# A change to a kernel

A Trainium2 kernel in raw Bass. Each change is traced through the code before it is run; then its result is given, and at the end why.

## The inputs

The reference program's inputs, by name, type and shape:

~~~text
x: float32 [6250, 256]
src: int32 [200000]
dst: int32 [200000]
edge_attr_128: float32 [200000, 128]
L0_gnn_W_edge: float32 [128, 256]
L0_gnn_b_edge: float32 [256]
L0_gnn_W1: float32 [256, 256]
L0_gnn_b1: float32 [256]
L0_gnn_W2: float32 [256, 256]
L0_gnn_b2: float32 [256]
L0_gnn_eps: float32 []
L0_gnn_gamma: float32 [256]
L0_gnn_beta: float32 [256]
L1_gnn_W: float32 [4, 256, 64]
L1_gnn_att: float32 [4, 128]
~~~

## The kernel

This version passes the check below. Parts that the changes do not touch are left out, as marked.

~~~python
from contextlib import ExitStack
import concourse.bass as bass
from concourse import mybir
ALU = mybir.AluOpType
ACT = mybir.ActivationFunctionType
AX = mybir.AxisListType
F32 = mybir.dt.float32
BF16 = mybir.dt.bfloat16
I32 = mybir.dt.int32
P = 128
NODES = 6250
EDGES = 200000
D = 256
HALF = D // P
EDGE_D = 128
HEADS = 4
HEAD_D = D // HEADS
J = 8
GROUP = P * J
GROUPS = -(-EDGES // GROUP)
EPAD = GROUPS * GROUP
RING = 4
ROUNDS = GROUPS // RING
PAIRS = J // 2
WIN = 128
ROW = D + HEADS
CHUNK = 448
CHUNKS = -(-NODES // CHUNK)
NPAD = CHUNK * CHUNKS
TAIL = NODES - CHUNK * (CHUNKS - 1)
TILES = 4
SUB = CHUNK // TILES
STEPS = CHUNKS // 2
ACC_W = NPAD + WIN
LINE = EPAD // P
BN_EPS = 1e-5
LN_EPS = 1e-5
SLOPE = 0.01
NEG = -1000.0
FAR = -1e30
TINY = 1e-37
FLOOR = -80.0
ES_LIMIT = 19.0
NEG_NEAR = -40.0
PARTS = 3
LAG = 3
WEIGHT_LOADS = 6
def build(nc, t):
    with ExitStack() as ctx:
        def sb(name, shape, dt=F32):
            return ctx.enter_context(nc.sbuf_tensor(name, shape, dt))
        def sem(name):
            return ctx.enter_context(nc.semaphore(name))
        def dram(name, shape, dt=F32):
            return nc.dram_tensor(name, shape, dt).ap()
# ... lines 56 to 61 left out
        acc = sb("acc", [P, HALF, ACC_W])
        node_x = sb("node_x", [P, HALF, NPAD])
        rows = sb("rows", [P, RING, J, ROW])
        edge_room = sb("edge_room", [P, ACC_W])
        edge_in = edge_room[:, 0:RING * GROUP].rearrange("p (r n) -> p r n", r=RING)
        den = edge_room[0:HEADS, :]
        onehot = sb("onehot", [P, 3, J, WIN])
# ... lines 69 to 103 left out
        mv = sb("mv", [P, HALF, 2])
# ... lines 105 to 122 left out
        early = node_x[:, :, :].rearrange("p k n -> p (k n)")
# ... lines 124 to 134 left out
        def halves(ap):
            return ap.rearrange("p (k n) -> p k n", k=HALF)
        def carve(room):
            used = [0]
            def take(*shape):
                size = 1
                for n in shape:
                    size *= n
                ap = room[:, used[0]:used[0] + size]
                used[0] += size
                names = "abc"[:len(shape)]
                sizes = dict(zip(names, shape))
                return ap.rearrange(f"p ({' '.join(names)}) -> p {' '.join(names)}", **sizes) if len(shape) > 1 else ap
            return take
# ... lines 149 to 166 left out
        out_c = onehot[:, 2, :, :].rearrange("p j n -> p (j n)").rearrange("p (s c) -> p s c", s=TILES)
        flat = acc[:, :, :].rearrange("p k n -> p (k n)")
        def acc_line(n):
            return flat[:, n * LINE * HEADS:(n + 1) * LINE * HEADS]
        def line_dst(n):
            return spare[:, n * LINE:(n + 1) * LINE].bitcast(I32)
# ... lines 173 to 179 left out
        def score_rows(n):
            return spare[:, n * J * HEADS:(n + 1) * J * HEADS]
        psum = ctx.enter_context(nc.psum_tensor("psum", [P, 8, 512], F32))
        banks = [psum[:, n, :] for n in range(8)]
# ... lines 184 to 213 left out
        def two(name):
            return [sem(f"{name}{b}_") for b in range(2)]
# ... lines 216 to 223 left out
        l_tail, top_ready, top_turned, top_one, top_all, mode_ready = (
            sem(f"l_{x}") for x in ("tail", "top", "topT", "top1", "topA", "mode"))
        tabs_out = sem("tabs_out")
        s_idx = [sem(f"s_idx{u}") for u in range(2)]
        s_rows = [sem(f"s_rows{u}") for u in range(2)]
        s_score = sem("s_score")
        s_stored = [sem(f"s_stored{u}") for u in range(2)]
        m_in = sem("m_in")
        m_pen = sem("m_pen")
        m_last, m_lastT, m_carry, m_carryT = (sem(f"m_{x}") for x in ("last", "lastT", "carry", "carryT"))
        m_done = sem("m_done")
        m_out = sem("m_out")
        f_copied, f_den, f_turn, f_mv, f_std, f_r, f_nrm, f_out, f_xt, f_half = (
            sem(f"f_{x}") for x in ("copied", "den", "turn", "mv", "std", "r", "nrm", "out", "xt", "half"))
        block = ctx.enter_context(nc.Block())
        def rounds(eng, body, finish_nodes=None, ends=0, begun=False, peeled=0):
            def until(lo, hi):
                with eng.Fori(lo, hi) as n:
                    for u in range(RING):
                        body(n + 1, u, (n + 1) * RING + u)
            def end(n):
                return eng.value_load(node_ends[0:1, ends, bass.ds(n, 1)], min_val=0, max_val=ROUNDS - 1)
            if not begun:
                for u in range(RING):
                    body(0, u, u)
            if finish_nodes is None:
                until(0, ROUNDS - 1 - peeled)
                for n in range(ROUNDS - peeled, ROUNDS):
                    for u in range(RING):
                        body(n, u, n * RING + u)
                return
            chunks = eng.value_load(node_ends[0:1, ends, CHUNKS + 1:CHUNKS + 2], min_val=0, max_val=CHUNKS - 1)
            with eng.If(chunks > 0):
                with eng.Fori(0, chunks) as c:
                    lo, hi = end(c), end(c + 1)
                    with eng.If(hi > lo):
                        until(lo, hi)
                    finish_nodes(c, hi * RING + RING - 1)
            lo = end(chunks)
            with eng.If(lo < ROUNDS - 1):
                until(lo, ROUNDS - 1)
            return chunks
        def last_nodes(eng, finish_nodes, c0):
            with eng.If(c0 < CHUNKS - 1):
                with eng.Fori(c0, CHUNKS - 1) as c:
                    finish_nodes(c, GROUPS)
            finish_nodes(CHUNKS - 1, GROUPS)
        def filled(g):
            return -(-(EDGES - (GROUPS - 1) * GROUP) // J) if isinstance(g, int) and g == GROUPS - 1 else P
        def last_outputs(eng, first_part, rest, last, c0):
            with eng.If(c0 < CHUNKS - 1):
                with eng.Fori(c0, CHUNKS - 1) as c:
                    rest(c)
                    first_part(c + 1)
            last(CHUNKS - 1)
        def first_round(i):
            return isinstance(i, int) and i == 0
        def pass_loads(sp, L, layer, fast=False):
            again = int(layer == 1 and not fast)
            def load_ends(i, u, g):
                of_padding = isinstance(g, int) and g == GROUPS
                base = 0 if of_padding else sp.value_load(plan[0:1, 0, bass.ds(g, 1)], min_val=0, max_val=NODES)
                if not (first_round(i) and g < 2):
                    sp.wait_ge(L.spread_hot, g - 1)
                    sp.sem_inc(passed, 1)
                sp.dma_start(dst_t[:, u % 2, :], t["dst_jp"][g].to_broadcast([P, GROUP])).then_inc(L.dst_in[u % 2], 16)
                if not first_round(i):
                    sp.wait_ge(L.edge_done, g - RING + 1)
                sp.sem_inc(passed, 1)
                sp.dma_start(ed_win[:, u, :], ed_parts[bass.ds(base, WIN), :]).then_inc(L.ed_in[u], 16)
            def load_nodes(c, done):
                sp.wait_ge(a_pe1, HALF * c)
                sp.sem_inc(passed, 1)
                sp.dma_start(x_in[0], t["x_t"][:, :, bass.ds(c * CHUNK, CHUNK)]).then_inc(a_in, 16)
            def body(i, u, g):
# ... lines 299 to 309 left out
                else:
                    if not first_round(i):
                        sp.wait_ge(L.group_done, g - RING + 1)
                    sp.dma_start(expo[:, u, :], expo_tab[g]).then_inc(L.edge_in[u], 16)
            rounds(sp, body)
# ... lines 315 to 318 left out
            if layer == 1:
                lo = (CHUNKS - 1) * CHUNK
                sp.wait_ge(f_half, 1)
                sp.dma_start(t["out"][lo + 2 * SUB:lo + 3 * SUB, :], out_c[0:SUB, 2, :]).then_inc(f_out, 16)
                sp.dma_start(t["out"][lo + 3 * SUB:NODES, :], out_c[0:TAIL - 3 * SUB, 3, :]).then_inc(f_out, 16)
        def gather(L, table, width, u, count=P):
            for j in range(J):
                nc.gpsimd.indirect_dma_start(
                    rows[0:count, u, j, 0:width], None, table,
                    bass.IndirectOffsetOnAxis(ap=idx[0:count, u, j:j + 1], axis=0)).then_inc(L.rows_in[u], 16)
        def pass_gathers(pool, L, layer, begun=False):
            table, width = (t["x"], D) if layer == 0 else (z_tab, ROW)
            again = int(layer == 1 and not begun)
            def body(i, u, g):
                if not first_round(i):
                    pool.wait_ge(L.group_done, g - RING + 1)
                    pool.sem_inc(passed, 1)
                pool.wait_ge(L.idx_in[u], 16 * (i + again) + 16)
                if not first_round(i):
                    pool.sem_inc(passed, 1)
                gather(L, table, width, u, filled(g))
            rounds(pool, body, begun=begun, peeled=1)
        def turn(pe, L, dst_sem):
            pe.sem_inc(passed, 1)
            for k in range(HALF):
                last = pe.transpose(turn_ps[:, k * WIN:(k + 1) * WIN], agg_sb[:, k * P:(k + 1) * P],
                                    ident[:, :])
            if L is layer1:
                last = pe.transpose(turn_ps[0:HEADS, HALF * WIN:(HALF + 1) * WIN], agg_sb[:, D:ROW],
                                    ident[:, :])
            last.then_inc(dst_sem, 1)
        def mlp_pe(pe, group_done):
            def finish_nodes(c, done):
                pe.wait_ge(w1x_ready, 1)
                pe.wait_ge(a_in, 16 * c + 16)
                pe.wait_ge(a_act2, c)
                for m in range(HALF):
                    for k in range(HALF):
                        pe.matmul(banks[6 + m][:, 0:CHUNK], w1x[:, k, m * P:(m + 1) * P], x_in[0][:, k, :],
                                  start=(k == 0), stop=False)
                pe.wait_ge(group_done, done)
                for m in range(HALF):
                    for k in range(HALF):
# ... lines 362 to 372 left out
        def mlp_act(act, bank1, bank2):
            def finish_nodes(c, done):
                act.wait_ge(const_in, 16 * WEIGHT_LOADS)
                for k in range(HALF):
                    act.wait_ge(a_pe1, 2 * c + k + 1)
                    act.activation(x_in[1][:, k, :], banks[bank1 + k][:, 0:CHUNK], ACT.Relu,
                                   bias=cols[:, 0, k:k + 1]).then_inc(a_act1, 1)
                act.wait_ge(a_pe2, c + 1)
                for k in range(HALF):
                    ins = act.activation(node_x[:, k, bass.ds(c * CHUNK, CHUNK)], banks[bank2 + k][:, 0:CHUNK],
                                         ACT.Identity, bias=cols[:, 1, k:k + 1])
                ins.then_inc(a_act2, 1)
            return finish_nodes
        def mlp_dve(dve, variant):
            prev = dve.alloc_register(f"prev_chunk{variant}")
            def statistics(c, n):
                for k in range(HALF):
                    dve.bn_stats(stats[:, k, bass.ds(c, 1), :].rearrange("p a s -> p (a s)"),
                                 node_x[:, k, bass.ds(c * CHUNK, n)])
            def finish_nodes(c, done):
                if isinstance(c, int):
                    dve.wait_ge(a_act2, c)
                    statistics(c - 1, CHUNK)
                    dve.wait_ge(a_act2, c + 1)
                    statistics(c, TAIL)
                else:
                    with dve.If(c > 0):
                        dve.wait_ge(a_act2, c)
                        dve.sem_inc(passed, 1)
                        dve.reg_mov(prev, c - 1)
                        statistics(dve.snap(prev, min_val=0, max_val=CHUNKS - 2), CHUNK)
            return finish_nodes
        def finish_nodes_pe(pe):
            def turn_tiles(x, out):
                for s in range(TILES):
                    for k in range(HALF):
                        last = pe.transpose(psum[0:SUB, out + s // 2, (s % 2) * D + k * P:(s % 2) * D + (k + 1) * P],
                                            x[:, k, s * SUB:(s + 1) * SUB], ident[:, :])
                    if out == 2 and s % 2 == 1:
                        last.then_inc(f_turn, 1)
                if out == 6:
                    last.then_inc(f_xt, 1)
            def turn_dens(x):
                pe.sem_inc(passed, 1)
                for s in range(TILES):
                    last = pe.transpose(turn_ps[0:SUB, s * HEADS:(s + 1) * HEADS], x[:, s * SUB:(s + 1) * SUB],
                                        ident[0:HEADS, 0:HEADS])
                last.then_inc(f_den, 1)
            def x_part(c):
                pe.wait_ge(f_copied, 3 * c + 1)
                pe.wait_ge(f_mv, c)
                turn_tiles(x_c, 6)
            def rest(c):
                pe.wait_ge(f_copied, 3 * c + 2)
                turn_dens(den_c)
                pe.wait_ge(f_copied, 3 * c + 3)
                turn_tiles(sums_c, 2)
                pe.wait_ge(f_den, 2 * c + 2)
            def last(c):
                pe.wait_ge(layer1.group_done, GROUPS)
                at = slice(c * CHUNK, (c + 1) * CHUNK)
                turn_dens(den[:, at])
                turn_tiles(acc[:, :, at], 2)
            return x_part, rest, last
        def finish_nodes_act(act, group_done):
            def x_part(c):
                act.wait_ge(f_turn, 2 * c)
                act.copy(x_c, node_x[:, :, bass.ds(c * CHUNK, CHUNK)]).then_inc(f_copied, 1)
            def deviation(c):
                act.activation(table_in[:, 0:1], ln_eps[:, :], ACT.Sqrt)
                act.wait_ge(f_mv, c + 1)
                act.activation(fin_s[0:SUB, :], fin_mv[0:SUB, :, 1], ACT.Sqrt, bias=ln_eps[0:SUB, :]).then_inc(f_std, 1)
                act.wait_ge(f_r, c + 1)
            def scale(tiles):
                for s in tiles:
                    ins = act.activation(out_c[0:SUB, s, :], out_c[0:SUB, s, :], ACT.Identity,
                                         bias=fin_m[0:SUB, s:s + 1], scale=fin_r[0:SUB, s:s + 1])
                ins.then_inc(f_nrm, 1)
            def store(c, tiles):
                act.wait_ge(f_nrm, c + 1)
                act.sem_inc(passed, 1)
                act.dma_start(t["out"][bass.ds(c * CHUNK, tiles * SUB), :].rearrange("(s p) c -> p s c", s=tiles),
                              out_c[0:SUB, 0:tiles, :]).then_inc(f_out, 16)
            def rest(c, done=GROUPS):
                at = bass.ds(c * CHUNK, CHUNK)
                act.wait_ge(group_done, done)
                act.copy(den_c, den[:, at]).then_inc(f_copied, 1)
                act.copy(sums_c, acc[:, :, at]).then_inc(f_copied, 1)
                deviation(c)
                scale(range(TILES))
                act.activation(table_in[:, 1:2], ln_eps[:, :], ACT.Exp)
                store(c, TILES)
            def last(c):
                deviation(c)
                scale(range(2))
                store(c, 2)
            return x_part, rest, last
        def finish_nodes_dve(dve):
            def x_part(c):
                at = c if isinstance(c, int) else bass.ds(c, 1)
                here = ln_mv[0:SUB, c, :, :] if isinstance(c, int) else ln_mv[0:SUB, at, :, :].rearrange(
                    "p c s q -> p (c s) q")
                dve.tensor_copy(fin_ln[0:SUB], here)
                dve.drain()
                dve.wait_ge(f_xt, c + 1)
                for s in range(TILES):
                    x = psum[0:SUB, 6 + s // 2, (s % 2) * D:(s % 2 + 1) * D]
                    dve.tensor_scalar(x, x, fin_ln[0:SUB, s, 0:1], fin_ln[0:SUB, s, 1:2], ALU.subtract, ALU.mult)
            def normalise(c):
                dve.wait_ge(f_den, 2 * c + 1)
                dve.tensor_scalar(fin_den[0:SUB], turn_ps[0:SUB, 0:TILES * HEADS].rearrange("p (s h) -> p s h", s=TILES),
                                  TINY, None, ALU.max)
                dve.drain()
                dve.reciprocal(fin_den[0:SUB], fin_den[0:SUB])
                dve.drain().then_inc(f_den, 1)
                dve.wait_ge(f_out, 16 * c)
                pair = lambda ap, h: ap[:, 2 * h:2 * h + 2]
                for h in range(2):
                    dve.wait_ge(f_turn, 2 * c + h + 1)
                    dve.tensor_tensor(pair(out_c[0:SUB], h).rearrange("p s (h f) -> p (s h) f", h=HEADS),
                                      psum[0:SUB, 2 + h, :].rearrange("p (s f) -> p s f", f=HEAD_D),
                                      pair(fin_den[0:SUB], h).rearrange("p s h -> p (s h)").unsqueeze(2).to_broadcast(
                                          [SUB, 2 * HEADS, HEAD_D]), ALU.mult)
                dve.drain()
                dve.tensor_tensor(out_c[0:SUB], out_c[0:SUB],
                                  psum[0:SUB, 6:8, :].rearrange("p b (s c) -> p (b s) c", s=2), ALU.add)
                dve.drain()
                for s in range(TILES):
                    dve.bn_stats(fin_stats[0:SUB, s, :], out_c[0:SUB, s, :])
                dve.drain()
                for s in range(TILES):
                    dve.bn_aggr(fin_mv[0:SUB, s, :], fin_stats[0:SUB, s, :])
                dve.drain().then_inc(f_mv, 1)
                dve.wait_ge(f_std, c + 1)
                dve.reciprocal(fin_r[0:SUB, :], fin_s[0:SUB, :])
                dve.drain()
                dve.scalar_tensor_tensor(fin_m[0:SUB, :], fin_mv[0:SUB, :, 0], -1.0, fin_r[0:SUB, :],
                                         ALU.mult, ALU.mult)
                dve.drain().then_inc(f_r, 1)
            def last(c):
                normalise(c)
                for s in range(2, TILES):
                    dve.tensor_scalar(out_c[0:SUB, s, :], out_c[0:SUB, s, :], fin_r[0:SUB, s:s + 1],
                                      fin_m[0:SUB, s:s + 1], ALU.mult, ALU.add)
                dve.drain().then_inc(f_half, 1)
            return x_part, normalise, last
        def pass_matmuls(pe, L, layer, fast=False):
            if layer == 1:
                x_part, rest, last_part = finish_nodes_pe(pe)
                def finish_nodes(c, done):
                    x_part(c)
                    rest(c)
# ... lines 525 to 528 left out
            def edge_products(i, u, g, pairs):
                for q in pairs:
                    if q == 0:
                        pe.wait_ge(L.edge_in[u], 16 * i + 16)
                    if not (first_round(i) and g == 0):
                        pe.wait_ge(L.summed, PAIRS * (g - 1) + q + 1)
                    for h in range(2):
                        j = 2 * q + h
                        out = banks[q][:, h * D:(h + 1) * D]
                        last = pe.matmul(out, edge_in[:, u, j * P:(j + 1) * P], w_edge[:, :], start=True, stop=True)
                    last.then_inc(L.edge_done, 1)
            def spread_ed(i, u, g):
                pe.wait_ge(L.spread_hot, g + 1)
                pe.wait_ge(L.ed_in[u % RING], 16 * (i + u // RING) + 16)
                for j in range(J):
                    last = pe.matmul(banks[0][:, j * PARTS * HEADS:(j + 1) * PARTS * HEADS],
                                     hot_t[:, j * P:(j + 1) * P], ed_win[:, u % RING, :], start=True, stop=True)
                last.then_inc(L.edge_done, 1)
            def sum_window(hot, u, dst_sem):
                for j in range(J):
                    last = pe.matmul(agg_ps[0:WIN, 0:width], onehot[:, hot, j, :], rows[:, u, j, 0:width],
                                     start=(j == 0), stop=(j == J - 1))
                last.then_inc(dst_sem, 1)
            def sum_first(u, g):
                pe.wait_ge(L.onehot_ready, g + 1)
                pe.wait_ge(L.msg_ready, msgs * (g + 1))
                sum_window(u % 2, u, L.agg_ready)
            def turn_first(g, at_start):
                pe.wait_ge(L.agg_copied, g + 1)
                if not at_start:
                    pe.wait_ge(L.group_done, g)
                turn(pe, L, L.turned)
            def extras(u, g):
                windows = pe.value_load(plan[0:1, 1, bass.ds(g, 1)], min_val=1, max_val=CHUNKS * 8)
                before = pe.value_load(plan[0:1, 2, bass.ds(g, 1)], min_val=0, max_val=1 << 20)
                with pe.If(windows > 1):
                    with pe.Fori(1, windows) as k:
                        pe.wait_ge(L.x_onehot, before + k)
                        sum_window(2, u, L.x_agg)
                        pe.wait_ge(L.x_copied, before + k)
                        turn(pe, L, L.x_turned)
            def body(i, u, g):
                n = g if first_round(i) else RING
                if layer == 0:
                    edge_products(i, u, g, range(PAIRS - 1))
                if n >= 2 and not fast:
                    extras((u - 2) % RING, g - 2)
                if n >= 1:
                    sum_first((u - 1) % RING, g - 1)
                if layer == 0:
                    edge_products(i, u, g, range(PAIRS - 1, PAIRS))
                if n >= 1:
                    turn_first(g - 1, n == 1)
                if fast and layer == 1:
                    spread_ed(i, u + 1, g + 1)
            if fast and layer == 1:
                spread_ed(0, 0, 0)
            c0 = rounds(pe, body, finish_nodes if fast else None, ends=1)
            if not fast:
                extras(RING - 2, GROUPS - 2)
            if layer == 1:
                x_part(c0 if fast else 0)
            sum_first(RING - 1, GROUPS - 1)
            turn_first(GROUPS - 1, False)
            if not fast:
                extras(RING - 1, GROUPS - 1)
            if layer == 1:
                last_outputs(pe, x_part, rest, last_part, c0 if fast else 0)
            else:
                last_nodes(pe, finish_nodes, 0)
        def pass_act(act, L, layer, fast=False):
            width = D if layer == 0 else ROW
            def copy_window(dst_sem):
                act.copy(agg_sb[:, 0:width], agg_ps[0:WIN, 0:width]).then_inc(dst_sem, 1)
            def copy_first(g, at_start):
                act.wait_ge(L.agg_ready, g + 1)
                if not at_start:
                    act.wait_ge(L.group_done, g)
                copy_window(L.agg_copied)
            def extras(g):
                windows = act.value_load(plan[0:1, 1, bass.ds(g, 1)], min_val=1, max_val=CHUNKS * 8)
                before = act.value_load(plan[0:1, 2, bass.ds(g, 1)], min_val=0, max_val=1 << 20)
                with act.If(windows > 1):
                    with act.Fori(1, windows) as k:
                        act.wait_ge(L.x_agg, before + k)
                        copy_window(L.x_copied)
            def body(i, u, g):
                start = first_round(i) and g == 0
                if layer == 0:
                    for q in range(PAIRS):
# ... lines 619 to 621 left out
                        pair = rows[:, u, 2 * q:2 * q + 2, 0:D]
                        act.activation(pair, pair, ACT.Relu).then_inc(L.msg_ready, 1)
                else:
                    if fast:
                        act.wait_ge(L.scored, g + 1)
                    else:
                        act.wait_ge(L.edge_in[u], 16 * i + 16)
                        act.wait_ge(L.rows_in[u], 16 * J * (i + 2))
                    ins = act.activation(rows[:, u, :, D:ROW], expo[:, u, :].rearrange("p (j h) -> p j h", j=J),
                                         ACT.Exp)
                    if fast:
                        ins = act.activation(expo_ps, expo[:, u, :], ACT.Exp)
                    ins.then_inc(L.summed, 1)
                    if not start:
                        copy_first(g - 1, first_round(i) and g == 1)
                if not start and not fast:
                    extras(g - 1)
            if layer == 1:
                x_part, rest, last_part = finish_nodes_act(act, L.group_done)
                def finish_nodes(c, done):
                    x_part(c)
                    rest(c, done)
            else:
                finish_nodes = mlp_act(act, 6, 6)
            c0 = rounds(act, body, finish_nodes if fast else None, ends=1)
            if layer == 1:
                x_part(c0 if fast else 0)
            copy_first(GROUPS - 1, False)
            if not fast:
                extras(GROUPS - 1)
            if layer == 1:
                last_outputs(act, x_part, rest, last_part, c0 if fast else 0)
            else:
                last_nodes(act, finish_nodes, 0)
        def pass_vector(dve, L, layer, fast=False):
            window_base = dve.alloc_register(f"window_base{layer}{fast}")
            def score_edges(i, u, g):
                js = lambda ap: ap.rearrange("p (j h) -> p j h", j=J)
                parts = banks[0][:, 0:J * PARTS * HEADS].rearrange("p (j q h) -> p j h q", j=J, q=PARTS)
                dve.wait_ge(L.edge_done, g + 1)
                dve.tensor_reduce(js(score[:, 2, :]), parts, AX.X, ALU.add)
                dve.drain()
# ... lines 664 to 669 left out
                dve.tensor_scalar(score[:, 2, :], lrelu[:, 0, :], 0.0, NEG_NEAR, ALU.is_equal, ALU.mult)
                dve.tensor_tensor(score[:, 0, :], lrelu[:, 0, :], lrelu[:, 1, :], ALU.subtract)
                dve.drain()
                dve.tensor_tensor(expo[:, u, :], score[:, 0, :], score[:, 2, :], ALU.add).then_inc(L.scored, 1)
            def add_window(base):
                at = bass.ds(base, WIN)
                last = dve.tensor_tensor(acc[:, :, at], acc[:, :, at],
                                         turn_ps[:, 0:HALF * WIN].rearrange("p (k n) -> p k n", k=HALF), ALU.add)
                if layer == 1:
                    last = dve.tensor_tensor(den[:, at], den[:, at],
                                             turn_ps[0:HEADS, HALF * WIN:(HALF + 1) * WIN], ALU.add)
                return last
            def make_hot_t(i, u, g):
                dve.wait_ge(L.dst_in[u % 2], 32 * i + 16 * (u // 2) + 16)
                if not (isinstance(g, int) and g == 0):
                    dve.wait_ge(L.edge_done, g)
                for q in range(4):
                    part = slice(q * GROUP // 4, (q + 1) * GROUP // 4)
                    last = dve.tensor_scalar(hot_t[:, part], dst_t[:, u % 2, part], node_at[:, bass.ds(g, 1)], None,
                                             ALU.is_equal)
                last.then_inc(L.spread_hot, 1)
            def finish(u, g):
                base = dve.value_load(plan[0:1, 0, bass.ds(g, 1)], min_val=0, max_val=NODES)
                if fast:
                    dve.wait_ge(L.turned, g + 1)
                    add_window(base)
                    dve.drain().then_inc(L.group_done, 1)
                    return
                windows = dve.value_load(plan[0:1, 1, bass.ds(g, 1)], min_val=1, max_val=CHUNKS * 8)
                before = dve.value_load(plan[0:1, 2, bass.ds(g, 1)], min_val=0, max_val=1 << 20)
                dve.wait_ge(L.turned, g + 1)
                add_window(base)
                with dve.If(windows > 1):
                    dve.tensor_copy(off_here[:, :], offsets(g))
                    with dve.Fori(1, windows) as k:
                        dve.drain()
                        dve.tensor_scalar(off_here[:, :], off_here[:, :], float(WIN), None, ALU.subtract)
                        dve.drain()
# ... lines 708 to 710 left out
                        add_window(dve.snap(window_base, min_val=0, max_val=NODES))
                dve.drain().then_inc(L.group_done, 1)
            def offsets(g):
                return dst_off[:, bass.ds(g, 1), :].rearrange("p g j -> p (g j)")
            def make_onehot(hot, off, dst_sem):
                dve.tensor_tensor(onehot[:, hot, :, :], off.unsqueeze(2).to_broadcast([P, J, WIN]),
                                  iota[:, :].unsqueeze(1).to_broadcast([P, J, WIN]), ALU.is_equal).then_inc(dst_sem, 1)
            def make_onehot_psum(hot, off):
                dve.tensor_tensor(onehot[:, hot, :, :], off.unsqueeze(2).to_broadcast([P, J, WIN]),
                                  iota_ps.unsqueeze(1).to_broadcast([P, J, WIN]),
                                  ALU.is_equal).then_inc(L.onehot_ready, 1)
            def body(i, u, g):
                if fast:
# ... lines 724 to 726 left out
                if layer == 0:
                    dve.wait_ge(L.rows_in[u], 16 * J * (i + 1))
                    def add_bias(q):
                        pair = rows[:, u, 2 * q:2 * q + 2, 0:D]
                        dve.tensor_tensor(pair, pair, b_edge[:, :].unsqueeze(1).to_broadcast([P, 2, D]), ALU.add)
                    def add_edges(q):
                        dve.wait_ge(L.edge_done, PAIRS * g + q + 1)
                        pair = rows[:, u, 2 * q:2 * q + 2, 0:D]
                        dve.tensor_tensor(pair, pair, banks[q][:, :].rearrange("p (j d) -> p j d", j=2),
                                          ALU.add).then_inc(L.summed, 1)
                    add_bias(0)
                    add_bias(1)
# ... lines 739 to 746 left out
                else:
# ... lines 748 to 750 left out
                    for q in range(2):
# ... lines 752 to 757 left out
                        dve.tensor_tensor(z, z, w.unsqueeze(3).to_broadcast([P, J // 2, HEADS, HEAD_D]),
                                          ALU.mult).then_inc(L.msg_ready, 1)
                if fast and layer == 1:
                    make_hot_t(i, u + 1, g + 1)
# ... lines 762 to 767 left out
                def finish_nodes(c, done):
                    x_part(c)
                    normalise(c)
# ... lines 771 to 780 left out
        def single0_loads(sp):
            def load_nodes(c, at):
                sp.wait_ge(a_sum, c)
                sp.sem_inc(passed, 1)
                sp.dma_start(x_in[0], t["x_t"][:, :, bass.ds(c * CHUNK, CHUNK)]).then_inc(a_in, 16)
            def body(i, u, g):
                if first_round(i):
                    return
                sp.wait_ge(layer0.rows_in[u], 16 * J * i)
                sp.dma_start(idx[:, u, :], t["src_idx"][g]).then_inc(layer0.idx_in[u], 16)
                sp.wait_ge(half_done, 2 * (g - RING) + 2)
                sp.dma_start(edge_in[:, u, :], t["edge_t"][g]).then_inc(layer0.edge_in[u], 16)
            c0 = rounds(sp, body, load_nodes)
            last_nodes(sp, load_nodes, c0)
        def single0_gathers(pool):
            def body(i, u, g):
                pool.wait_ge(half_done, 2 * (g - RING) + 5)
                pool.sem_inc(passed, 1)
                pool.wait_ge(layer0.idx_in[u], 16 * i + 16)
                pool.sem_inc(passed, 1)
                gather(layer0, t["x"], D, u, filled(g))
            rounds(pool, body, begun=True, peeled=1)
        def single0_matmuls(pe):
            def edge_products(i, u, g, b):
                if b == 0:
                    pe.wait_ge(layer0.edge_in[u], 16 * i + 16)
                if not (first_round(i) and g == 0):
                    pe.wait_ge(added, 2 * g + b - 1)
                for q in range(2):
                    bank = banks[2 * b + q]
                    pe.matmul(bank[:, 0:2 * D], ones_bf[:, :], bias_rhs[:, :], start=True, stop=False)
                    for h in range(2):
                        j = 4 * b + 2 * q + h
                        last = pe.matmul(bank[:, h * D:(h + 1) * D], edge_in[:, u, j * P:(j + 1) * P], w_edge[:, :],
                                         start=False, stop=(h == 1))
                return last
            def sum_half(u, g, b, early):
                if b == 0:
                    pe.wait_ge(layer0.onehot_ready, g + 1)
                    if not early:
                        pe.wait_ge(layer0.agg_copied, g - 1)
                pe.wait_ge(layer0.msg_ready, 2 * g + b + 1)
                for j in range(4 * b, 4 * b + 4):
                    last = pe.matmul(banks[4 + u % 2][:, 0:D], onehot[:, u % 2, j, :], rows[:, u, j, 0:D],
                                     start=(j == 0), stop=(j == J - 1))
                return last
            def turn_window(u, g, early):
                pe.wait_ge(layer0.agg_copied, g + 1)
                if not early:
                    pe.wait_ge(layer0.group_done, g - 1)
                for k in range(HALF):
                    last = pe.transpose(banks[6 + u % 2][:, k * WIN:(k + 1) * WIN], agg_sb[:, k * P:(k + 1) * P],
                                        ident[:, :])
                return last
            def body(i, u, g):
                n = g if first_round(i) else GROUPS
                if n >= 3:
                    turn_window((u - 3) % RING, g - 3, n < 5)
                if n >= 2:
                    sum_half((u - 2) % RING, g - 2, 1, n < 4)
                edge_products(i, u, g, 0).then_inc(half_done, 1)
                if n >= 1:
                    sum_half((u - 1) % RING, g - 1, 0, n < 3)
                edge_products(i, u, g, 1).then_inc(half_done, 1)
            def first_product(c):
                pe.wait_ge(a_sum, c + 1)
                for m in range(HALF):
                    for k in range(HALF):
                        last = pe.matmul(banks[2 + m][:, 0:CHUNK], w1[:, k, m * P:(m + 1) * P],
                                         acc[:, k, bass.ds(c * CHUNK, CHUNK)], start=(k == 0), stop=(k == HALF - 1))
                    last.then_inc(a_pe1, 1)
            def second_product(c):
                pe.wait_ge(a_act1, 2 * c + 2)
                for m in range(HALF):
                    for k in range(HALF):
                        last = pe.matmul(banks[m][:, 0:CHUNK], w2[:, k, m * P:(m + 1) * P], x_in[1][:, k, :],
                                         start=(k == 0), stop=(k == HALF - 1))
                    last.then_inc(a_pe2, 1)
            def finish_nodes(c, at):
                pe.wait_ge(added, 2 * at + 1)
                with pe.If(c > 0):
                    second_product(c - 1)
                pe.wait_ge(added, 2 * at + 2)
                first_product(c)
                pe.wait_ge(a_act2, c + 1)
                pe.wait_ge(a_act1, 2 * c + 2)
            def finish_last(c, at):
                first_product(c)
                pe.wait_ge(a_act2, c + 1)
                second_product(c)
# ... lines 871 to 874 left out
            turn_window(u(GROUPS - 3), GROUPS - 3, False)
            sum_half(u(GROUPS - 2), GROUPS - 2, 1, False).then_inc(half_done, 1)
            sum_half(u(GROUPS - 1), GROUPS - 1, 0, False).then_inc(half_done, 1)
            turn_window(u(GROUPS - 2), GROUPS - 2, False).then_inc(half_done, 1)
            sum_half(u(GROUPS - 1), GROUPS - 1, 1, False).then_inc(half_done, 1)
            turn_window(u(GROUPS - 1), GROUPS - 1, False).then_inc(half_done, 1)
            pe.wait_ge(added, 2 * GROUPS)
            with pe.If(c0 > 0):
                second_product(c0 - 1)
            last_nodes(pe, finish_last, c0)
        def single0_act(act):
            def relu(u, g, b):
                act.wait_ge(added, 2 * g + b + 1)
                half = rows[:, u, 4 * b:4 * b + 4, 0:D]
                act.activation(half, half, ACT.Relu).then_inc(layer0.msg_ready, 1)
            def copy_window(u, g, halves):
                act.wait_ge(half_done, halves)
                act.copy(agg_sb[:, 0:D], banks[4 + u % 2][:, 0:D]).then_inc(layer0.agg_copied, 1)
            def body(i, u, g):
                relu(u, g, 0)
                if not (first_round(i) and g < 2):
                    copy_window((u - 2) % RING, g - 2, 2 * g + 1)
                relu(u, g, 1)
            def first_relu(c):
                for k in range(HALF):
                    act.wait_ge(a_pe1, 2 * c + k + 1)
                    act.activation(x_in[1][:, k, :], banks[2 + k][:, 0:CHUNK], ACT.Relu,
                                   bias=cols[:, 0, k:k + 1]).then_inc(a_act1, 1)
            before = act.alloc_register("chunk_before")
            def second_bias(c):
                for k in range(HALF):
                    act.wait_ge(a_pe2, 2 * c + k + 2)
                    ins = act.activation(node_x[:, k, bass.ds(c * CHUNK, CHUNK)], banks[k][:, 0:CHUNK],
                                         ACT.Identity, bias=cols[:, 1, k:k + 1])
                ins.then_inc(a_act2, 1)
            def finish_nodes(c, at):
                with act.If(c > 0):
                    act.reg_mov(before, c - 1)
                    second_bias(act.snap(before, min_val=0, max_val=CHUNKS - 2))
                first_relu(c)
            def finish_last(c, at):
                first_relu(c)
                second_bias(c)
# ... lines 918 to 927 left out
        def single0_vector(dve):
            def step():
                dve.drain()
            def add_edges(i, u, g, b):
                dve.wait_ge(half_done, 2 * g + b + 1)
                half = rows[:, u, 4 * b:4 * b + 4, 0:D]
                dve.tensor_tensor(half, half, psum[:, 2 * b:2 * b + 2, :].rearrange("p b (j d) -> p (b j) d", j=2),
                                  ALU.add).then_inc(added, 1)
            def make_onehot(u, g):
                n = J
                here = dst_off[:, bass.ds(g, 1), 0:n].rearrange("p g j -> p (g j)")
                dve.tensor_tensor(onehot[:, u % 2, 0:n, :], here.unsqueeze(2).to_broadcast([P, n, WIN]),
                                  iota_turn[(u + 1) % 2].unsqueeze(1).to_broadcast([P, n, WIN]),
                                  ALU.is_equal).then_inc(layer0.onehot_ready, 1)
            def add_window(u, g, halves):
                base = dve.value_load(plan[0:1, 0, bass.ds(g, 1)], min_val=0, max_val=NODES)
                at = bass.ds(base, WIN)
                dve.wait_ge(half_done, halves)
                dve.tensor_tensor(acc[:, :, at], acc[:, :, at],
                                  banks[6 + u % 2][:, 0:HALF * WIN].rearrange("p (k n) -> p k n", k=HALF), ALU.add)
                dve.drain().then_inc(layer0.group_done, 1)
            def body(i, u, g):
                dve.wait_ge(layer0.rows_in[u], 16 * J * (i + 1))
                add_edges(i, u, g, 0)
                make_onehot(u, g)
                if not (first_round(i) and g < 3):
                    add_window((u - 3) % RING, g - 3, 2 * g + 1)
                add_edges(i, u, g, 1)
            prev = dve.alloc_register("prev_chunk_single")
            def add_nodes(c):
                chunk = acc[:, :, bass.ds(c * CHUNK, CHUNK)]
                dve.wait_ge(a_in, 16 * c + 16)
                dve.scalar_tensor_tensor(chunk, x_in[0], eps1[:, 0:1], chunk, ALU.mult, ALU.add).then_inc(a_sum, 1)
            def statistics(c, n):
                for k in range(HALF):
                    dve.bn_stats(stats[:, k, bass.ds(c, 1), :].rearrange("p a s -> p (a s)"),
                                 node_x[:, k, bass.ds(c * CHUNK, n)])
            def earlier_statistics(c, back):
                with dve.If(c > back - 1):
                    dve.wait_ge(a_act2, c + 2 - back)
                    dve.sem_inc(passed, 1)
                    dve.reg_mov(prev, c - back)
                    statistics(dve.snap(prev, min_val=0, max_val=CHUNKS - 2), CHUNK)
            def finish_nodes(c, at):
                add_nodes(c)
                earlier_statistics(c, 2)
            def finish_last(c, at):
                add_nodes(c)
                if isinstance(c, int):
                    dve.wait_ge(a_act2, c + 1)
                    statistics(c - 1, CHUNK)
                else:
                    earlier_statistics(c, 1)
# ... lines 981 to 991 left out
        def nodes(c):
            return slice(c * CHUNK, (c + 1) * CHUNK)
# ... lines 994 to 1022 left out
            def load_x(c):
                if c >= 4:
                    sp.wait_ge(l_res, c - 3)
                sp.sem_inc(passed, 1)
                sp.dma_start(buf_x[c % 4], t["x_t"][:, :, nodes(c)]).then_inc(l_in[c % 4], 16)
            def table_rows(tab, c):
                return tab[nodes(c), :].rearrange("(s p) c -> p s c", s=TILES)
# ... lines 1030 to 1161 left out
            def turn_nodes(c):
                pe.wait_ge(l_res, c + 1)
                if c >= 2:
                    pe.wait_ge(l_stat, c - 1)
                for s in range(TILES):
                    at = slice(c * CHUNK + s * SUB, c * CHUNK + (s + 1) * SUB)
                    for k in range(HALF):
                        last = pe.transpose(psum[0:SUB, 6 * (c % 2) + s // 2, (s % 2) * D + k * P:(s % 2) * D + (k + 1) * P],
                                            node_x[:, k, at], ident[:, :])
                last.then_inc(l_turn, 1)
            def project(c):
                for s in range(TILES):
                    at = slice(c * CHUNK + s * SUB, c * CHUNK + (s + 1) * SUB)
                    if c >= 1:
                        pe.wait_ge(l_zc, TILES * (c - 1) + s + 1)
                    for k in range(HALF):
                        last = pe.matmul(psum[0:SUB, 2 + s, 0:D + 2 * HEADS], node_x[:, k, at], wz[:, k, :],
                                         start=(k == 0), stop=(k == 1))
                    last.then_inc(l_z, 1)
# ... lines 1181 to 1217 left out
            def batch_norm(c):
                if c >= 2:
                    act.wait_ge(l_res, c - 1)
                for k in range(HALF):
                    ins = act.activation(buf_r[c % 2][:, k, :], node_x[:, k, nodes(c)], ACT.Relu,
                                         bias=bn_shift[:, k:k + 1], scale=bn_scale[:, k:k + 1])
                ins.then_inc(l_bn, 1)
            def deviation(c):
                act.wait_ge(l_stat, c + 1)
                act.activation(ln_std[0:SUB, c % 2, :], ln_mv[0:SUB, c, :, 1], ACT.Sqrt,
                               bias=ln_eps[0:SUB, :]).then_inc(l_std, 1)
            def scale_rows(c):
                act.wait_ge(l_rstd, c + 1)
                if c >= 2:
                    act.wait_ge(l_es, c - 1)
                    act.wait_ge(l_zout[c % 2], 16 * (c // 2))
                for s in range(TILES):
                    act.wait_ge(l_z, TILES * c + s + 1)
                    act.activation(z_sb[c % 2][0:SUB, s, :], psum[0:SUB, 2 + s, 0:D + 2 * HEADS], ACT.Copy,
                                   scale=ln_rstd[0:SUB, c % 2, s:s + 1]).then_inc(l_zc, 1)
# ... lines 1238 to 1256 left out
            def step(ins=None):
                dve.drain()
# ... lines 1259 to 1368 left out
            def residual(c):
                dve.wait_ge(l_in[c % 4], 16 * (c // 4) + 16)
                dve.wait_ge(l_bn, c + 1)
                dve.tensor_tensor(node_x[:, :, nodes(c)], buf_x[c % 4], buf_r[c % 2], ALU.add).then_inc(l_res, 1)
            def statistics(c):
                dve.wait_ge(l_turn, c + 1)
                for s in range(TILES):
                    dve.bn_stats(fin_stats[0:SUB, s, :], psum[0:SUB, 6 * (c % 2) + s // 2, (s % 2) * D:(s % 2 + 1) * D])
                step()
                for s in range(TILES):
                    dve.bn_aggr(ln_mv[0:SUB, c, s, :], fin_stats[0:SUB, s, :])
                dve.drain().then_inc(l_stat, 1)
            def deviation(c):
                dve.wait_ge(l_std, c + 1)
                if c >= 2:
                    dve.wait_ge(l_zc, TILES * (c - 1))
                dve.reciprocal(ln_rstd[0:SUB, c % 2, :], ln_std[0:SUB, c % 2, :])
                dve.drain().then_inc(l_rstd, 1)
                dve.tensor_copy(ln_mv[0:SUB, c, :, 1], ln_rstd[0:SUB, c % 2, :])
# ... lines 1388 to 1488 left out
def kernel(x, src, dst, edge_attr_128, L0_gnn_W_edge, L0_gnn_b_edge, L0_gnn_W1, L0_gnn_b1, L0_gnn_W2, L0_gnn_b2,
# ... lines 1490 to 1527 left out
    for name, a in arrays.items():
        a = np.ascontiguousarray(a)
        feeds[f"in_{name}"] = a
        t[name] = nc.dram_tensor(f"in_{name}", a.shape, mybir.dt.from_np(a.dtype), kind="ExternalInput").ap()
    t["out"] = nc.dram_tensor("out_0", (NODES, D), F32, kind="ExternalOutput").ap()
# ... lines 1533 to 1536 left out
~~~

## The check

Each version is built for the chip and then run in the instruction-level simulator with its race detector on. The run must end, and the outputs must be finite and agree with the reference within bounds. A version can fail by a data race, a semaphore race, a deadlock, NaN or inf, wrong values, a read of memory that it has not written, or a refusal by the build. The simulator fills memory that was never written with NaN and refuses most reads of bytes that still belong to an earlier tile.

## Change 1, to the kernel above

~~~diff
--- before.py
+++ after.py
@@ -233,8 +233,8 @@
         m_last, m_lastT, m_carry, m_carryT = (sem(f"m_{x}") for x in ("last", "lastT", "carry", "carryT"))
         m_done = sem("m_done")
         m_out = sem("m_out")
-        f_copied, f_den, f_turn, f_mv, f_std, f_r, f_nrm, f_out, f_xt, f_half = (
-            sem(f"f_{x}") for x in ("copied", "den", "turn", "mv", "std", "r", "nrm", "out", "xt", "half"))
+        f_copied, f_den, f_turn, f_mv, f_std, f_r, f_nrm, f_out, f_xt, f_half, f_read = (
+            sem(f"f_{x}") for x in ("copied", "den", "turn", "mv", "std", "r", "nrm", "out", "xt", "half", "read"))
         block = ctx.enter_context(nc.Block())
         def rounds(eng, body, finish_nodes=None, ends=0, begun=False, peeled=0):
             def until(lo, hi):
@@ -427,7 +427,7 @@
                 turn_dens(den_c)
                 pe.wait_ge(f_copied, 3 * c + 3)
                 turn_tiles(sums_c, 2)
-                pe.wait_ge(f_den, 2 * c + 2)
+                pe.wait_ge(f_read, c + 1)
             def last(c):
                 pe.wait_ge(layer1.group_done, GROUPS)
                 at = slice(c * CHUNK, (c + 1) * CHUNK)
@@ -489,10 +489,12 @@
                 pair = lambda ap, h: ap[:, 2 * h:2 * h + 2]
                 for h in range(2):
                     dve.wait_ge(f_turn, 2 * c + h + 1)
-                    dve.tensor_tensor(pair(out_c[0:SUB], h).rearrange("p s (h f) -> p (s h) f", h=HEADS),
+                    ins = dve.tensor_tensor(pair(out_c[0:SUB], h).rearrange("p s (h f) -> p (s h) f", h=HEADS),
                                       psum[0:SUB, 2 + h, :].rearrange("p (s f) -> p s f", f=HEAD_D),
                                       pair(fin_den[0:SUB], h).rearrange("p s h -> p (s h)").unsqueeze(2).to_broadcast(
                                           [SUB, 2 * HEADS, HEAD_D]), ALU.mult)
+                    if h == 0:
+                        ins.then_inc(f_read, 1)
                 dve.drain()
                 dve.tensor_tensor(out_c[0:SUB], out_c[0:SUB],
                                   psum[0:SUB, 6:8, :].rearrange("p b (s c) -> p (b s) c", s=2), ALU.add)
@@ -549,6 +551,20 @@
                     last = pe.matmul(agg_ps[0:WIN, 0:width], onehot[:, hot, j, :], rows[:, u, j, 0:width],
                                      start=(j == 0), stop=(j == J - 1))
                 last.then_inc(dst_sem, 1)
+            def sum_turned(u, g, early):
+                pe.wait_ge(L.onehot_ready, g + 1)
+                if not early:
+                    pe.wait_ge(L.group_done, g)
+                for j in range(J):
+                    if j % (J // msgs) == 0:
+                        pe.wait_ge(L.msg_ready, msgs * g + j // (J // msgs) + 1)
+                    hot = onehot[:, u % 2, j, :]
+                    for k in range(HALF):
+                        pe.matmul(banks[4 + k][:, 0:WIN], rows[:, u, j, k * P:(k + 1) * P], hot,
+                                  start=(j == 0), stop=(j == J - 1))
+                    last = pe.matmul(banks[2][0:HEADS, 0:WIN], rows[:, u, j, D:ROW], hot,
+                                     start=(j == 0), stop=(j == J - 1))
+                last.then_inc(L.turned, 1)
             def sum_first(u, g):
                 pe.wait_ge(L.onehot_ready, g + 1)
                 pe.wait_ge(L.msg_ready, msgs * (g + 1))
@@ -573,14 +589,17 @@
                     edge_products(i, u, g, range(PAIRS - 1))
                 if n >= 2 and not fast:
                     extras((u - 2) % RING, g - 2)
+                if fast:
+                    if n >= 1:
+                        sum_turned((u - 1) % RING, g - 1, n == 1)
+                    spread_ed(i, u + 1, g + 1)
+                    return
                 if n >= 1:
                     sum_first((u - 1) % RING, g - 1)
                 if layer == 0:
                     edge_products(i, u, g, range(PAIRS - 1, PAIRS))
                 if n >= 1:
                     turn_first(g - 1, n == 1)
-                if fast and layer == 1:
-                    spread_ed(i, u + 1, g + 1)
             if fast and layer == 1:
                 spread_ed(0, 0, 0)
             c0 = rounds(pe, body, finish_nodes if fast else None, ends=1)
@@ -588,9 +607,11 @@
                 extras(RING - 2, GROUPS - 2)
             if layer == 1:
                 x_part(c0 if fast else 0)
-            sum_first(RING - 1, GROUPS - 1)
-            turn_first(GROUPS - 1, False)
-            if not fast:
+            if fast:
+                sum_turned(RING - 1, GROUPS - 1, False)
+            else:
+                sum_first(RING - 1, GROUPS - 1)
+                turn_first(GROUPS - 1, False)
                 extras(RING - 1, GROUPS - 1)
             if layer == 1:
                 last_outputs(pe, x_part, rest, last_part, c0 if fast else 0)
@@ -632,7 +653,7 @@
                     if fast:
                         ins = act.activation(expo_ps, expo[:, u, :], ACT.Exp)
                     ins.then_inc(L.summed, 1)
-                    if not start:
+                    if not start and not fast:
                         copy_first(g - 1, first_round(i) and g == 1)
                 if not start and not fast:
                     extras(g - 1)
@@ -646,8 +667,8 @@
             c0 = rounds(act, body, finish_nodes if fast else None, ends=1)
             if layer == 1:
                 x_part(c0 if fast else 0)
-            copy_first(GROUPS - 1, False)
             if not fast:
+                copy_first(GROUPS - 1, False)
                 extras(GROUPS - 1)
             if layer == 1:
                 last_outputs(act, x_part, rest, last_part, c0 if fast else 0)
@@ -679,6 +700,10 @@
                     last = dve.tensor_tensor(den[:, at], den[:, at],
                                              turn_ps[0:HEADS, HALF * WIN:(HALF + 1) * WIN], ALU.add)
                 return last
+            def add_turned(base):
+                at = bass.ds(base, WIN)
+                dve.tensor_tensor(acc[:, :, at], acc[:, :, at], psum[:, 4:6, 0:WIN], ALU.add)
+                dve.tensor_tensor(den[:, at], den[:, at], banks[2][0:HEADS, 0:WIN], ALU.add)
             def make_hot_t(i, u, g):
                 dve.wait_ge(L.dst_in[u % 2], 32 * i + 16 * (u // 2) + 16)
                 if not (isinstance(g, int) and g == 0):
@@ -692,7 +717,7 @@
                 base = dve.value_load(plan[0:1, 0, bass.ds(g, 1)], min_val=0, max_val=NODES)
                 if fast:
                     dve.wait_ge(L.turned, g + 1)
-                    add_window(base)
+                    add_turned(base)
                     dve.drain().then_inc(L.group_done, 1)
                     return
                 windows = dve.value_load(plan[0:1, 1, bass.ds(g, 1)], min_val=1, max_val=CHUNKS * 8)
~~~

### Trace

**Step 1. The diff, hunk by hunk.**
1. A new semaphore, `f_read`.
2. PE `rest(c)` waits for `f_read >= c + 1` in place of `f_den >= 2 * c + 2`.
3. DVE `normalise`: the h=0 `tensor_tensor`, which reads bank 2, increments `f_read`.
4. A new `sum_turned`: rows are stationary and onehot moves. It writes banks 4 and 5 `[:, 0:128]` and bank 2 `[0:4, 0:128]`, and increments `L.turned`.
5. PE `body`: the fast branch runs `sum_turned(g-1)`, then `spread_ed(g+1)`, then returns.
6. PE tail: fast uses `sum_turned`; otherwise the old pair and `extras` remain.
7. ACT `body` and tail: no `copy_first` when fast.
8. A new `add_turned`, which `finish` calls when fast. It reads `psum[:, 4:6, 0:WIN]` and `banks[2][0:HEADS, 0:WIN]`.

**Step 2. Shapes and arithmetic.** A matmul computes lhsT.T @ rhs. `rows[:, u, j, k*P:(k+1)*P]` is [128 edges, 128 features] and `hot` is [128 edges, 128 nodes], so the result is [features, nodes]. That is the layout that the transpose of `agg_sb` used to give. For the denominators, [128, 4] against [128, 128] gives [4, 128], the shape of `den[:, at]`. `psum[:, 4:6, 0:WIN]` is [128, 2, 128], matching `acc[:, :, at]`. Each DVE add has one SBUF and one PSUM tensor input, and all is fp32. Operands are legal.

**Step 3. Accumulation flags.** Three groups are open at once across j = 0..7. Does one `start` clear another's bits? The Trainium skill's PSUM page limits the clear to the one bank holding the output, in the quadrants written. The groups are in banks 4, 5 and 2. The k=0 group uses only bank 4, k=1 only bank 5. Each starts at j=0 and adds for j=1..7. Bits left in bank 2 by earlier transposes are cleared at j=0. The sums are right.

**Step 4. The inputs of `sum_turned`.** `msgs` and its value lie in left-out lines. The DVE loop `for q in range(2)` increments `msg_ready` once per half of J//2 = 4 edges, which fits msgs = 2. Waits then fall at j=0 for 2g+1 and j=4 for 2g+2. For g=0 these are 1 and 2; for g=1, 3 and 4. The exact rows of each half are not printed; the view `[P, J // 2, HEADS, HEAD_D]` fits four rows per half. `D:ROW` for all eight j comes from one ACT exp, signalled with the later activation through `L.summed`. The DVE lines that wait for it are left out; the weights it multiplies by likely come from that later activation, so the first `msg_ready` should already follow it. No printed line contradicts this.

**Step 5. PE against DVE on the three banks in steady state.** Trips:
- g=0: n=0, no sum; `spread_ed(1)`.
- g=1: `sum_turned(0)`, early, no `group_done` wait; `turned` becomes 1. DVE `finish(0)` waits for `turned >= 1`, adds, drains, and `group_done` becomes 1.
- g=2: `sum_turned(1)` waits for `group_done >= 1`, so the DVE reads of group 0 are over.
- Tail: `sum_turned(3, GROUPS-1)` waits for `group_done >= GROUPS - 1`.

Both adds precede the drain that carries the increment, so the wait covers all three banks.

**Step 6. Bank 2 is shared with the chunk output.** `turn_tiles(sums_c, 2)` fills banks 2 and 3, and DVE reads bank 2 at h=0. The next `sum_turned` overwrites bank 2 columns 0:128. Is it held? `rest(c)` ends with `f_read >= c + 1`. `ins.then_inc(f_read, 1)` fires on completion of the h=0 instruction, once per chunk: chunk 0 gives 1, chunk 1 gives 2. Bank 3 may still be read by h=1, but `sum_turned` does not touch it. In the other direction, `turn_tiles` follows `f_copied >= 3c+3`. ACT reaches that after `group_done >= done`, where done = 4*hi+3. The last PE sum before it is group 4*hi+2, which that value covers. Both directions are ordered.

**Step 7. What the replaced `f_den` wait guarded.** It protected `turn_ps` until DVE had copied the denominators out. Each chunk adds one on PE and one on the DVE drain after the reciprocal. The h=0 instruction follows that drain in DVE order, so `f_read >= c+1` implies the old condition. Between `rest(c)` and the next `turn_tiles(…, 2)` there is always `x_part(c+1)`, which waits for `f_mv >= c+1`; this covers the h=1 read of bank 3 too. In `last_outputs` the order `rest(c); first_part(c+1); last` keeps it.

**Step 8. Waits that left with ACT's `copy_first`.** They were `agg_ready >= g+1`, `group_done >= g`, and PE's `agg_copied >= g+1`. Three consequences need checking.
- Can DVE add group g while ACT copies `acc` and `den` in `rest(c)`? That add needs `turned >= g+1` from PE `body(g+1)`, which comes after PE `finish_nodes`, itself waiting for `f_copied >= 3c+3`. In the tail, ACT `rest` waits for `group_done >= GROUPS`. This remains ordered.
- Can ACT run ahead and overwrite `expo_ps` or rows? ACT waits for `L.scored >= g+1`. The old copy in ACT `body(g)` concerned group g-1 and never protected the `expo_ps` values of group g from the write for g+1. The DVE body is partly left out, but what it relied on there is unchanged.
- Can `onehot[u % 2]` be rewritten too soon? `turned` used to come after the sum through agg and transpose; now it is on the last sum matmul. PE matmuls complete in program order, so any DVE order built on `turned` still means the sum has read its onehot.

**Step 9. Deadlock.** PE `body(g)` waits for `onehot_ready >= g`, `group_done >= g-1`, both messages of g-1, then `spread_hot`. The old body also waited for all these before `spread_ed`, plus ACT's copy. None of these is a new wait ahead of `spread_ed`, though `group_done` now comes before the sum. `f_read` needs `f_turn >= 2c+1`, already issued by PE before waiting, and `f_out >= 16c`, from the prior chunk's store. No cycle follows. A hidden DVE wait on `agg_ready` or `agg_copied` would hang; no printed one exists.

**Step 10. Other residents of banks 2, 4, 5.** The definitions of `agg_ps`, `turn_ps`, `iota_ps` and `expo_ps` are left out. Layer 0's general path occupies banks 0 to 3 with edge products and 6 and 7 with the MLP, so `agg_ps` and `turn_ps` are likely in 4 and 5, which PE already wrote during this pass. `iota_ps` cannot persist in banks 2, 3, 6 or 7, since `turn_tiles` fills whole banks there on 112 partitions. It could be in spare columns of 4 or 5 only by being ordered against PE writes. `expo_ps` is transient and could be in bank 2, where it would collide with `sum_turned`; nothing printed places it there. This is the residual risk.

**Step 11. Start and non-fast path.** Before group 0, `project` used banks 2 to 5 and ACT read them out. The messages of group 0 depend on table gathers that follow those reads. Non-fast passes keep `sum_first`, `turn_first`, `extras` and `copy_first`. The early `return` applies only when fast; `last_nodes(pe, finish_nodes, 0)` has no fast start chunk, which fits layer 0 running only non-fast here.

**Step 12. Weighing.** No fault follows from the printed lines. The riskiest new access is the `sum_turned` write to bank 2 beside the chunk output. It is closed by `pe.wait_ge(f_read, c + 1)` one way, and by `group_done` through `f_copied` the other. The unseen place of `expo_ps` and `iota_ps` leaves some chance of a bank conflict. The forecast is a pass.

Verdict before the run: it passes the check (chance of passing: 77 in 100).

### Result

The version passed the check. It also gave the right result on a Trainium2 chip.

## Why change 1 passed

A near version failed with a data race:

~~~text
PsumBankConflict: PSUM bank conflict (core 0): PE WRITE(psum) and the earlier DVE READ(psum) both use PSUM bank 2, partitions 0-31, and nothing orders them: the earlier instruction is DVE instruction #1964 and engine PE is only synchronized with DVE instructions through #1963.
Prior Instruction I-11037 : DVE TensorTensor wait:S[f_turn]>=R[DVE_tmp_11026] out=[dt.float32@onehot_set+2048:[[3072, 112], [1, 512]]] in=[dt.float32@psum_set+1024:[[4096, 112], [1, 512]], dt.float32@fin_den_set:[[16, 112], [1, 8], [0, 64]]] op=AluOpType.mult 
[cut]
~~~

From that version to this one:

~~~diff
--- before.py
+++ after.py
@@ -234,6 +234,6 @@
         m_done = sem("m_done")
         m_out = sem("m_out")
-        f_copied, f_den, f_turn, f_mv, f_std, f_r, f_nrm, f_out, f_xt, f_half = (
-            sem(f"f_{x}") for x in ("copied", "den", "turn", "mv", "std", "r", "nrm", "out", "xt", "half"))
+        f_copied, f_den, f_turn, f_mv, f_std, f_r, f_nrm, f_out, f_xt, f_half, f_read = (
+            sem(f"f_{x}") for x in ("copied", "den", "turn", "mv", "std", "r", "nrm", "out", "xt", "half", "read"))
         block = ctx.enter_context(nc.Block())
         def rounds(eng, body, finish_nodes=None, ends=0, begun=False, peeled=0):
@@ -428,5 +428,5 @@
                 pe.wait_ge(f_copied, 3 * c + 3)
                 turn_tiles(sums_c, 2)
-                pe.wait_ge(f_den, 2 * c + 2)
+                pe.wait_ge(f_read, c + 1)
             def last(c):
                 pe.wait_ge(layer1.group_done, GROUPS)
@@ -490,8 +490,10 @@
                 for h in range(2):
                     dve.wait_ge(f_turn, 2 * c + h + 1)
-                    dve.tensor_tensor(pair(out_c[0:SUB], h).rearrange("p s (h f) -> p (s h) f", h=HEADS),
+                    ins = dve.tensor_tensor(pair(out_c[0:SUB], h).rearrange("p s (h f) -> p (s h) f", h=HEADS),
                                       psum[0:SUB, 2 + h, :].rearrange("p (s f) -> p s f", f=HEAD_D),
                                       pair(fin_den[0:SUB], h).rearrange("p s h -> p (s h)").unsqueeze(2).to_broadcast(
                                           [SUB, 2 * HEADS, HEAD_D]), ALU.mult)
+                    if h == 0:
+                        ins.then_inc(f_read, 1)
                 dve.drain()
                 dve.tensor_tensor(out_c[0:SUB], out_c[0:SUB],
~~~

The easiest place to break is bank 2. `turn_tiles(sums_c, 2)` leaves chunk sums there, DVE reads them in the h=0 multiply, and the next `sum_turned` now writes `banks[2][0:HEADS, 0:WIN]`. In the kernel before the change, the next printed PE write of bank 2 was the following chunk's `turn_tiles`, behind `pe.wait_ge(f_mv, c)` in `x_part`.

The near version kept `pe.wait_ge(f_den, 2 * c + 2)`. DVE's share of `f_den` comes from the drain after the reciprocal, before the multiply. The message fits: PE is ordered through DVE #1963, while #1964, a `mult` of `psum_set+1024` (2 × 512, bank 2) by `fin_den_set`, is still open. The PE write is likely the `sum_turned` head product; its instruction is cut, but partitions 0-31 fit its four rows.

Here `ins.then_inc(f_read, 1)` sits on the h=0 read itself and PE waits for `f_read >= c + 1`. The deciding rule is the message's: two engines may not use one bank and quadrant unordered. The Trainium skill's PSUM page says the same of the chip. The reverse direction holds through `group_done`, then `f_copied`.

The trace in hindsight. The forecast was right. Step 6 decided it: the new bank 2 write follows `f_read >= c + 1`, incremented by the read itself. Step 7 correctly adds that this implies the old `f_den` condition, and that `f_mv >= c+1` covers the h=1 read of bank 3. The recounted values hold: 4*hi+3 covers groups through 4*hi+2, and the message waits for g=1 are 3 and 4. Steps 4, 8 and 10 rested partly on left-out lines: `msgs`, the DVE waits for the weights, and the places of `expo_ps` and `iota_ps`. The passing run found no conflict or hang from them in the simulator; the chip run shows only a right result.

To carry over. When a change makes PE write a PSUM bank whose earlier contents another engine still reads, check that the semaphore PE waits on is incremented by that read or by something that follows its completion, such as a drain, not by an earlier step of the same routine.
